# A change to a kernel

A Trainium2 kernel in raw Bass. Each change is traced through the code before it is run; then its result is given, and at the end why.

## The inputs

The reference program's inputs, by name, type and shape:

~~~text
x: float32 [12500, 64]
src: int32 [212500]
dst: int32 [212500]
edge_attr_64: float32 [212500, 64]
edge_weight1: float32 [212500, 1]
L0_gnn_conv1_Wl: float32 [64, 64]
L0_gnn_conv1_bl: float32 [64]
L0_gnn_conv1_Wr: float32 [64, 64]
L0_gnn_mlp_W1: float32 [64, 64]
L0_gnn_mlp_b1: float32 [64]
L0_gnn_mlp_W2: float32 [64, 64]
L0_gnn_mlp_b2: float32 [64]
L0_gnn_conv2_Wl: float32 [64, 64]
L0_gnn_conv2_bl: float32 [64]
L0_gnn_conv2_Wr: float32 [64, 64]
L1_gnn_u: float32 [16, 64]
L1_gnn_W1: float32 [128, 64]
L1_gnn_b1: float32 [64]
L1_gnn_g1: float32 [64]
L1_gnn_be1: float32 [64]
L1_gnn_W2: float32 [128, 64]
L1_gnn_b2: float32 [64]
L1_gnn_g2: float32 [64]
L1_gnn_be2: float32 [64]
L2_gnn_weight: float32 [64, 64]
L2_gnn_h_bias: float32 [64]
L3_gnn_W: float32 [64, 64]
L3_gnn_b: float32 [64]
~~~

## The kernel

This version passes the check below. Parts that the changes do not touch are left out, as marked.

~~~python
import concourse.bass as bass
from concourse import mybir
from contextlib import ExitStack
P = 128
N = 12500
E = 212500
H = 64
NT = -(-N // P)
NP = NT * P
C = 13
GROUPS = -(-E // (P * C))
ITERS = GROUPS // 2
# ... lines 13 to 15 left out
TB = 7
NB = NT // TB
BN = TB * P
# ... lines 19 to 34 left out
EARLY = NB - 1
# ... lines 36 to 38 left out
PART_SCALE = 4096.0
TOP = 16384.0
ROOT_E = 462
COUNT_UNIT = 2.0 ** -9
assert GROUPS == P and NB * TB == NT and NB % 2 == 0 and COARSE * FINE * SPAN == P * FC
W_CONV1, W_MLP1, W_MLP2, W_CONV2, W_L1X, W_L1E, W_L1Z, W_L2, W_L3 = 0, 1, 2, 4, 5, 6, 7, 8, 9
C_BL1, C_B1, C_B2, C_BZ, C_G2, C_BE2 = range(6)
R_B2, R_BL2, R_B1, R_HB, R_B3, R_G1, R_BE1 = range(7)
def gnn_program(nc, x_rows, x_feat, src_idx, dst_idx, src_flat, dst_flat, att, edge_feat, consts, valid, weights,
# ... lines 48 to 50 left out
    ALU, ACT, AX = mybir.AluOpType, mybir.ActivationFunctionType, mybir.AxisListType
    V, S, T = nc.vector, nc.scalar, nc.tensor
    ctx = ExitStack()
    with ctx:
        def sb(name, shape, dt=f32):
            return ctx.enter_context(nc.sbuf_tensor(name, shape, dt))
        def sem(name):
            return ctx.enter_context(nc.semaphore(name))
        def sems(name, n=2):
            return [sem(f"{name}{i}") for i in range(n)]
# ... lines 61 to 82 left out
        ident, iota0 = cst[:, 0, :], cst[:, 1, :]
# ... lines 84 to 86 left out
        ones = sb("ones", [P, P])
        wts = sb("wts", [P, weights.shape[1], H])
# ... lines 89 to 97 left out
        dinv = sb("dinv", [P, NT])
# ... lines 99 to 101 left out
        stats = sb("stats", [H, 2 * NB, 6])
        sta = area[:, 0:2 * BN].rearrange("p (s n) -> p s n", s=2)
        stb = area[:, 2 * BN:4 * BN].rearrange("p (s n) -> p s n", s=2)
        nod = area[:, 4 * BN:4 * BN + 6 * TB * H].rearrange("p (s a t f) -> p s a t f", s=2, a=3, f=H)
        ln = sb("ln", [P, 2, 3, TB])
        eft = sta
# ... lines 108 to 152 left out
        scale = sb("scale", [P, 2, 2])
        chk = sb("chk", [P, 4])
        ok_i = sb("ok_i", [1, 1], i32)
        ident_h = sb("ident_h", [P, 2, P], f16)
# ... lines 157 to 162 stand in the diff
        scaled_in = [emsg[:, 0, :, :], emsg[:, 1, :, :], accum[:, 0, :, :], accum[:, 1, :, :]]
        values_in = [t[:, h, 0:C * H].rearrange("p (c f) -> p c f", f=H) for t in (stb, sta) for h in range(2)]
        def onehots_of(t, kind=f8):
            return t.bitcast(kind).rearrange("p (c w) -> p c w", w=W)
# ... lines 167 to 169 left out
        block_rows = sta[:, 0, :].bitcast(f16).rearrange("p (u t a f) -> p u t a f", u=2, t=TB, a=2)
        FEW = 10
        sums_a, sums_b = wide[:, NT * H:NT * H + FEW * TB * H], area[:, 2 * BN:2 * BN + (NB - FEW) * TB * H]
        need = sb("need", [1, EARLY, EACH])
        reach = sb("reach", [1, GROUPS - BEFORE])
        chk_n = sb("chk_n", [1, 2])
        banks = ctx.enter_context(nc.psum_tensor("banks", [P, 8, 512], f32))
        bank = [banks[:, i, :] for i in range(8)]
# ... lines 178 to 185 left out
        s_dst, s_par, s_att, s_xf, s_deg = sem("dst_in"), sem("params_in"), sem("att_in"), sem("xfeat_in"), sem("deg_moved")
        s_set = sem("constants_set")
        s_pair = sem("edge_weights_in")
        s_lim = sem("setup_steps")
        s_win = sem("windows_known")
        s_gate = sem("gate")
        s_pre = sem("pass_prepared")
        s_shift = s_norm = sem("windows_shifted_or_weights_centred")
        s_pass = sem("pass_done")
        s_table = sem("table_stored")
        s_weighed = sem("onehots_placed")
        def hold(eng, s, value):
            eng.wait_ge(s, value)
            eng.sem_inc(s_gate, 1)
        class Pass:
            def __init__(self, name, gathers=True, sums=True):
# ... lines 202 to 205 left out
                self.onehot = sem(f"{name}_onehot")
                self.summed = sem(f"{name}_summed")
                self.added = sem(f"{name}_added")
# ... lines 209 to 213 left out
        s_emm = sem("edge_product")
        s_eh = sem("edge_act")
        s_esq = sem("edge_squared")
        s_eacc = sems("edge_accumulated")
        s_est = sems("edge_stored")
        s_hl, s_mul = sems("act_loaded", RING), sem("act_scaled")
        s_mad, s_msg = sem("act_shifted"), sem("message")
        s_oh, s_hi, s_lo = sems("message_onehots_moved", RING), sem("message_high"), sem("message_low")
        s_fold = sem("residual_steps")
        s_mean, s_zmean = sem("mean_steps"), sem("z_means")
        b_half, b_heads, b_res = sem("b_x_halves_in"), sem("b_lists_in"), sem("b_rows_in")
        b_find, b_fine, b_tab = sem("b_search_steps"), sem("b_fine_heads_in"), sem("b_fine_table")
        b_raw = sems("b_spans_in")
        b_pre, b_turn, b_ready = sem("b_fields"), sem("b_turned"), sem("b_fields_by_edge")
        b_oh, b_mm, b_ev = sem("b_onehot_steps"), sem("b_products"), sem("b_counts")
        b_st = sems("b_stored")
        b_sum, b_kept = sem("b_conv1_sums"), sem("b_conv1_kept")
        x_mm, x_ev, x_top, y_top = sem("x_products"), sem("x_kept"), sem("x_scale_steps"), sem("y_scale_steps")
        s_ok_in, s_ok = sem("counts_check_steps"), sem("counts_checked")
        h_in = [sems(f"h_slot{u}_half_in") for u in range(2)]
# ... lines 234 to 239 stand in the diff
        class Turns:
            def __init__(self, name, steps, stores=True, of=None):
                self.steps = steps
                self.turn = sems(f"{name}_turn") if of is None else of.turn
                if stores:
                    self.stored = sems(f"{name}_stored") if of is None else of.stored
            def wait(self, eng, i, h, step):
                eng.wait_ge(self.turn[h], i * self.steps + step)
                if eng is nc.scalar or eng is nc.gpsimd:
                    eng.sem_inc(s_gate, 1)
        def done(ins, d, h):
            ins.then_inc(d.turn[h], 1)
        d_conv1, d_z, d_l1, d_l2 = (Turns("d_conv1", 7), Turns("d_z", 3, stores=False), Turns("d_l1", 15),
                                    Turns("d_l2", 13))
        d_norm = Turns("d_norm", 11, of=d_l1)
        d_mlp, d_dense = Turns("d_mlp", 11, stores=False), Turns("d_dense", 20)
        d_conv2 = Turns("d_conv2", 18, of=d_dense)
        DENSE_PERIOD = 120
# ... lines 258 to 265 stand in the diff
            eng.wait_ge(s_win, 1)
            return eng.value_load(span_i[0:1, 0:1], min_val=0, max_val=NP) // W + 1
        def group(t, g):
            return t[bass.ds(g, 1), :, :].rearrange("a p c -> (a p) c")
        def load_lists(sp, n_win, used, edge=False):
# ... lines 271 to 281 left out
        def gather(pool, p, n_win, windows, table, used, before, to=gath):
# ... lines 283 to 312 left out
        def add_windows(dve, p, n_win, before, width=H, weigh=False, scale=None):
# ... lines 314 to 373 left out
        def by_tile(t, b):
            return t[:, bass.ds(b * TB, TB)].rearrange("p (t o) -> p t o", o=1).to_broadcast([P, TB, H])
# ... lines 376 to 379 left out
        def nb(h, j):
            return bank[4 * h + j]
        def nodes(h, j):
            return nb(h, j)[:, 0:TB * H].rearrange("p (t f) -> p t f", t=TB)
        def halves(t, h, lo, hi):
            return [t[lo:hi, h, j * HB:(j + 1) * HB] for j in range(2)]
        def turns(eng, d, steps, place=lambda step: step, period=None, written_out=False):
            period = period or d.steps
            lag = period // 2
            even = [(place(step), 0, 0, step, work) for step, work in steps]
            odd = [(place(step) + lag, 1, 0, step, work) for step, work in steps if place(step) + lag <= period]
            late = [(place(step) + lag - period, 1, 1, step, work) for step, work in steps if place(step) + lag > period]
            def run(i, parts):
                for _, h, back, step, work in sorted(parts, key=lambda part: part[:2]):
                    d.wait(eng, i - back, h, step)
                    ins = work(2 * (i - back) + h, h)
                    if ins is None:
                        eng.sem_inc(d.turn[h], 1)
                    else:
                        done(ins, d, h)
            run(0, even + odd)
            if written_out:
                for i in range(1, DITERS):
                    run(i, even + odd + late)
            else:
                with eng.Fori(1, DITERS) as i:
                    run(i, even + odd + late)
            run(DITERS, late)
        def open_turns(pe, d):
            for h in range(2):
                pe.sem_inc(d.turn[h], 1)
# ... lines 411 to 428 left out
        def node_by_feat(src):
            def work(b, h):
                for t in range(TB):
                    j, at = divmod(t, 4)
                    last = T.matmul(nb(h, 1 + j)[H:P, at * P:(at + 1) * P], nod[:, h, src, t, :], ident,
                                    start=True, stop=True)
                return last
            return work
        def take_feat(b, h):
            S.copy(sta[H:P, h, 0:4 * P], nb(h, 1)[H:P, 0:4 * P])
            return S.copy(sta[H:P, h, 4 * P:BN], nb(h, 2)[H:P, 0:3 * P])
        def times_w(w):
            def work(b, h):
                for t in range(TB):
                    last = T.matmul(nb(h, 3)[:, t * H:(t + 1) * H], sta[H:P, h, t * P:(t + 1) * P], wts[H:P, w, :],
                                    start=True, stop=True)
                return last
            return work
        def sums_to_sta(b, h):
# ... lines 448 to 461 left out
        def ln_scale(to):
            def work(b, h):
                return V.tensor_tensor(nod[:, h, to, :, :], nod[:, h, 1, :, :], over_features(ln[:, h, 1, :]),
                                       ALU.mult)
            return work
        def keep_resid(b, h):
            return S.copy(tiles(resid, b), nod[:, h, 1, :, :])
        def ln_dve(first):
            return [(first, ln_sum), (first + 1, ln_center), (first + 3, ln_var), (first + 5, ln_rstd)]
        def ln_act(first):
            return [(first + 2, ln_square), (first + 4, ln_std)]
        def add_resid(b, h, j=0):
            return V.tensor_tensor(nod[:, h, 1, :, :], nodes(h, j), tiles(resid, b), ALU.add)
# ... lines 475 to 492 left out
        def scale_dve(dve, w, src, s):
            V.tensor_reduce(top[:, w:w + 1], src, AX.XY, ALU.max, apply_absolute_value=True).then_inc(s, 1)
            dve.wait_ge(s, 2)
            V.tensor_reduce(scale[0:1, w, 0:1], bank[7][0:1, 0:P], AX.X, ALU.max).then_inc(s, 1)
# ... lines 497 to 499 left out
            V.reciprocal(scale[0:1, w, 0:1], scale[0:1, w, 1:2]).then_inc(s, 1)
            dve.wait_ge(s, 6)
            V.tensor_copy(scale[:, w, :], bank[7][:, P:P + 2]).then_inc(s, 1)
        def scale_pe(pe, w, s):
            pe.wait_ge(s, 1)
            T.matmul(bank[7][0:1, 0:P], top[:, w:w + 1], ident, start=True, stop=True).then_inc(s, 1)
            pe.wait_ge(s, 5)
            T.matmul(bank[7][:, P:P + 2], ones[0:1, :], scale[0:1, w, :], start=True, stop=True).then_inc(s, 1)
# ... lines 508 to 534 left out
        def coarse_dve(dve):
# ... lines 536 to 549 left out
            V.tensor_reduce(found[:, 0, :], head_cmp, AX.X, ALU.add).then_inc(b_find, 1)
# ... lines 551 to 554 left out
        def fine_dve(dve):
# ... lines 556 to 560 left out
            V.tensor_reduce(found[:, 1, :], fine_cmp, AX.X, ALU.add).then_inc(b_find, 1)
# ... lines 562 to 568 left out
        def fields_dve(dve, b, u, nth):
# ... lines 570 to 585 left out
            V.tensor_reduce(caught[:, bass.ds(b, 1)], r_v, AX.X, ALU.add).then_inc(b_pre, 1)
# ... lines 587 to 612 left out
        def build_pe(pe):
            def turn(b):
# ... lines 615 to 670 left out
        def counts_in(sp, k, each=None):
# ... lines 672 to 687 left out
        def product(pe, k, i, t, to, of, end):
            u, n = t % 2, ND_PAIR // 2 * (DITERS * k + i) + t // 2
            for half in range(2):
                hold(pe, h_in[u][half], 16 * (n + 1))
                for s in range(half * NT // 2, (half + 1) * NT // 2):
                    last = T.matmul(to, tile_in[u].bitcast(f8)[:, s * P:(s + 1) * P],
                                    of[:, s, :, :].rearrange("p a f -> p (a f)"),
                                    start=(s == 0 and end), stop=(s == NT - 1))
                last.then_inc(h_mm[k], 1)
        def times_counts(pe, k, src):
            for i in range(DITERS):
                for t in range(2 * TB):
                    hold(pe, h_red[k - 1], 2 * TB * i + t + 1)
                    to = bank[t % 2][:, 0:2 * H]
                    T.matmul(to, ident_h[:, 1, :], parts[src][:, 2 * TB * i + t, :, :].rearrange("p a f -> p (a f)"),
                             start=True, stop=False)
                    product(pe, k, i, t, to, parts[src], False)
            pe.wait_ge(h_mm[k], 2 * ND_PAIR * DITERS + 4)
            pe.sem_inc(h_mm[k + 1], 4)
        def hop_dve(dve, k, to):
            dve.sem_inc(h_red[k - 1], 2)
            def tile(i, t):
                u, at, b = t % 2, bass.ds(2 * TB * i + t, 1), 4 * (2 * TB * i + t)
                hold(dve, h_mm[k], 2 * (ND_PAIR * i + t) + 6)
                V.tensor_reduce(nod[:, u, 0, 0, :], bank[u][:, 0:2 * H].rearrange("p (a f) -> p f a", a=2),
                                AX.X, ALU.add).then_inc(h_dve[k - 1], 1)
                hold(dve, h_dve[k - 1], b + 1)
                dve.sem_inc(h_red[k - 1], 1)
                V.tensor_scalar(nod[:, u, 1, 0, :], nod[:, u, 0, 0, :], dinv2[:, at], 1.0 / COUNT_UNIT,
                                ALU.mult, ALU.mult).then_inc(h_dve[k - 1], 1)
                hold(dve, h_dve[k - 1], b + 2)
                def part(a):
                    return parts[to][:, at, a, :].rearrange("p t f -> p (t f)")
                V.tensor_copy(part(0), nod[:, u, 1, 0, :]).then_inc(h_dve[k - 1], 1)
                hold(dve, h_dve[k - 1], b + 3)
                V.tensor_tensor(part(1), nod[:, u, 1, 0, :], part(0), ALU.subtract).then_inc(h_dve[k - 1], 1)
            with dve.Fori(0, DITERS) as i:
                for t in range(2 * TB):
# ... lines 726 to 732 stand in the diff
                work(b, 1).then_inc(l_turn, 1)
        def part_load(act, b, j):
            n = NB * b + j
# ... lines 736 to 738 left out
        def high_of_block(k):
            return lambda b, h: V.tensor_copy(block_rows[:, k % 2, :, 0, :], nod[:, h, 0, :, :])
        def low_of_block(k):
            return lambda b, h: V.tensor_tensor(block_rows[:, k % 2, :, 1, :], nod[:, h, 0, :, :],
                                                block_rows[:, k % 2, :, 0, :], ALU.subtract)
        def keep_block(k):
            return lambda b, h: S.copy(parts[0][:, bass.ds(b * TB, TB), :, :], block_rows[:, k % 2, :, :, :])
        def early_act(act, b, k, groups):
# ... lines 747 to 753 stand in the diff
                if k == EARLY:
                    act.wait_ge(f_sc, j + 1)
                    S.copy(tiles(parts_of(1, 0), j), nod[:, j % 2, 0, :, :]).then_inc(f_hi, 1)
        def part_product(pe, b, k, j, last_block=False):
# ... lines 758 to 764 stand in the diff
                    T.matmul(to, ident_h[:, 1, :], parts[0][:, j * TB + t, :, :].rearrange("p a f -> p (a f)"),
                             start=True, stop=False)
                for s in range(TB):
                    last = T.matmul(to, part_in[u].bitcast(f8)[:, t, s * P:(s + 1) * P],
                                    block_rows[:, k % 2, s, :, :].rearrange("p a f -> p (a f)"),
                                    start=(s == 0 and not last_block), stop=(s == TB - 1))
            last.then_inc(c_mm, 1)
        def att_group(pe, q, k, h):
            hold(pe, p_att.added, q + 1)
            hold(pe, p_att.onehot, q + 1)
            pe.wait_ge(p_att.rows_in[h], 16 * C * (k + 1))
# ... lines 776 to 791 stand in the diff
            with pe.Fori(0, EARLY // 2) as i:
                for s in range(2 * EACH):
                    att_group(pe, BEFORE + 2 * EACH * i + s, BEFORE // 2 + EACH * i + s // 2, s % 2)
                    step(2 * i + s // EACH, s // EACH, s % EACH)
            for s in range(EACH - 1):
                q = BEFORE + EACH * (EARLY - 1) + s
                att_group(pe, q, q // 2, q % 2)
                step(EARLY - 1, EARLY - 1, s)
            pe.wait_ge(p_att.summed, GROUPS + RING)
            pe.sem_inc(h_mm[1], 1)
            step(EARLY, EARLY, 0)
            for j in range(NB):
                part_product(pe, EARLY, EARLY, j, last_block=True)
                if j == NB - 2:
                    pe.wait_ge(c_mm, NB * EARLY + j + 3)
# ... lines 807 to 812 stand in the diff
            dve.sem_inc(p_att.added, 2)
            dve.sem_inc(c_ev, 3)
            def place(q, h):
# ... lines 816 to 835 left out
            def part_added(b, j):
                n, u = NB * b + j, j % 2
                hold(dve, c_mm, n + 3)
                hold(dve, c_ev, 2 * n + 3)
                V.tensor_tensor(hop_sums(j), hop_sums(j), hi_lo(u, 1)[:, :, 0, :], ALU.add).then_inc(c_ev, 1)
                hold(dve, c_ev, 2 * n + 4)
# ... lines 842 to 851 stand in the diff
            V.memset(sums_b, 0.0).then_inc(s_pre, 1)
            dve.wait_ge(s_pre, 9)
            with dve.Fori(0, BEFORE // 2) as i:
# ... lines 855 to 857 left out
            with dve.Fori(0, EARLY // 2) as i:
# ... lines 859 to 863 left out
            for s in range(EACH - 1):
                q = BEFORE + EACH * (EARLY - 1) + s
# ... lines 866 to 868 left out
                step(EARLY - 1, EARLY - 1, s)
            step(EARLY, EARLY, 0)
# ... lines 871 to 874 left out
            for j in range(NB):
                part_added(EARLY, j)
                dve.wait_ge(c_ev, 2 * (NB * EARLY + j) + 5)
                if j >= 2:
                    dve.wait_ge(f_lo, j - 1)
                V.scalar_tensor_tensor(nod[:, j % 2, 0, :, :], hop_sums(j), 1.0 / COUNT_UNIT, by_tile(dinv2, j), ALU.mult,
# ... lines 881 to 883 left out
            to_parts(NB - 1)
# ... lines 885 to 890 left out
        def edges_to_sums_sp(sp, n_win, early=False):
# ... lines 892 to 925 left out
        def _(sp):
# ... lines 927 to 934 left out
            for t, src in ((wts[:, :, :], weights), (col[:, :], cols), (row[:, :, :], rows), (val[:, :], valid)):
# ... lines 936 to 948 left out
            with sp.If(ok > 0):
# ... lines 950 to 953 left out
                def store_last(i, h):
                    hold(sp, d_dense.turn[h], i * d_dense.steps + 1)
# ... lines 956 to 964 left out
                back_to_rows(sp)
                edges_to_sums_sp(sp, n_win, early=True)
                counts_in(sp, 1)
# ... lines 968 to 974 stand in the diff
                for h in range(2):
                    store_out(DITERS, h)
                for h in range(2):
                    sp.wait_ge(d_out.stored[h], 16 * DITERS + 16)
# ... lines 979 to 997 left out
        def edges_to_sums_pool(pool, n_win, tables, before, early=False):
# ... lines 999 to 1001 left out
            def scaled(s, k, q):
                hold(pool, s_hl[s], 16 * (k + 1))
                hold(pool, s_msg, q + 1)
                pool.tensor_tensor(scaled_in[s], values_in[s], bn[:, 1:2, :].to_broadcast([P, C, H]), ALU.mult)\
                    .then_inc(s_mul, 1)
            pool.sem_inc(s_mul, RING if early else 2)
            if early:
                with pool.Fori(0, ITERS // 2) as j:
                    for s in range(RING):
                        scaled(s, j, RING * j + s)
            else:
                with pool.Fori(0, n_win) as w:
                    with pool.Fori(0, ITERS) as i:
                        for h in range(2):
                            scaled(h, w * ITERS + i, 2 * (w * ITERS + i) + h)
# ... lines 1017 to 1022 left out
        def _(pool):
            pool.iota(thr[:, :], pattern=[[P * D, BATCHES]], base=0, channel_multiplier=D,
                      allow_small_or_imprecise_dtypes=True).then_inc(s_set, 1)
            pool.memset(ones[:, :], 1.0).then_inc(s_set, 1)
# ... lines 1027 to 1031 left out
            pool.iota(need[:, :, :], pattern=[[BN, EARLY], [0, EACH]], base=BN, channel_multiplier=0,
# ... lines 1033 to 1050 left out
        def _(act):
# ... lines 1052 to 1063 left out
            S.activation(dinv[:, :], dinv2[:, :], ACT.Sqrt).then_inc(s_dg, 1)
# ... lines 1065 to 1101 left out
            def z_silu(b, h):
                return S.activation(sta[0:H, h, :], blk(feat, 0, H, b), ACT.Silu, scale=bnz[:, 2:3], bias=bnz[:, 3:4])
# ... lines 1104 to 1107 left out
            def edges_to_sums_act(n_win, early=False):
# ... lines 1109 to 1147 left out
                turns(act, d_z, [(2, z_to_feat)])
# ... lines 1149 to 1151 left out
                if early:
                    turns(act, d_norm, [(1, silu_in_place), (5, ln_square), (7, ln_std)])
                else:
                    turns(act, d_l1, [(1, z_silu), *ln_act(4), (11, keep_resid), (13, take_feat)])
            n_win = n_windows(act)
            ok = counts_hold(act)
            with act.If(ok > 0):
                turns(act, d_dense, [*ln_act(7), (14, keep_resid), (16, take_feat), (17, sta_to_root)],
                      DENSE_AT.get, DENSE_PERIOD)
                edges_to_sums_act(n_win, early=True)
                with act.Fori(0, EARLY // 2) as i:
                    for k in range(2):
# ... lines 1164 to 1170 stand in the diff
                S.activation(dinv[:, :], dinv2[:, :], ACT.Sqrt).then_inc(s_dg, 1)
                act.wait_ge(s_pass, 2)
                turns(act, d_conv2, [(1, root_to_sta), *ln_act(5), (12, keep_resid), (14, take_feat),
                                     (15, sta_to_root)])
                edges_to_sums_act(n_win)
                act.wait_ge(s_pass, 4)
                turns(act, d_l2, [(1, sums_to_sta), *ln_act(4), (11, keep_resid), (13, keep_hop)])
                for k in range(2):
                    act.wait_ge(s_pass, 5 + k)
                    turns(act, d_hop[k], [(1, sums_to_sta), (5, keep_hop)])
                act.wait_ge(s_pass, 7)
                turns(act, d_hop[2], [(1, sums_to_sta), (6, take_feat), *ln_act(10)])
        @block.tensor
        def _(pe):
            pe.wait_ge(s_set, 6)
            pe.wait_ge(b_find, 3)
            T.matmul(bank[4][:, 0:COARSE], ones[0:COARSE, :], iota_w[0:COARSE, 0, 0:COARSE], start=True, stop=True)\
                .then_inc(b_find, 1)
            pe.wait_ge(s_lim, 3)
            T.matmul(bank[0][:, 0:P], diag[:, :], ident, start=True, stop=True)
            T.matmul(bank[1][:, 0:P], base_f[:, :], ident, start=True, stop=True).then_inc(s_lim, 1)
            pe.wait_ge(s_lim, 8)
            pe.wait_ge(s_set, 6)
            T.matmul(bank[2][:, 0:P], ones[:, :], diag[:, :], start=True, stop=True)
            T.matmul(bank[3][0:1, 0:P], lim[:, 2:3], ident, start=True, stop=True).then_inc(s_lim, 1)
# ... lines 1196 to 1199 left out
            for g in range(NB):
                half, at = divmod(g, NB // 2)
# ... lines 1202 to 1211 left out
            T.matmul(bank[7][0:NT, 0:P], rmean[:, :], ident, start=True, stop=True).then_inc(s_dg, 2)
            pe.wait_ge(s_ok_in, 3)
            T.matmul(bank[6][:, 0:3], ones[:, :], chk[:, 0:3], start=True, stop=True)
            T.matmul(bank[6][0:1, P:2 * P], chk[:, 1:2], ident, start=True, stop=True).then_inc(s_ok_in, 1)
            def mlp_by_feat(b, h):
                for t in range(TB):
                    last = T.matmul(nb(h, t // 4)[0:H, (t % 4) * P:(t % 4 + 1) * P], nod[:, h, 0, t, :], ident,
                                    start=True, stop=True)
                return last
            def mlp_layer(w, to, src):
                def work(b, h):
                    pe.sem_inc(s_gate, 1)
                    for j in range(2):
                        last = T.matmul(nb(h, to + j)[0:H, 0:HB], wts[0:H, w, :], halves(src, h, 0, H)[j],
# ... lines 1226 to 1228 left out
            def mlp_by_node(b, h):
                for t in range(TB):
                    last = T.matmul(nb(h, 2 + t // 4)[:, (t % 4) * P:(t % 4 + 1) * P], sta[0:H, h, t * P:(t + 1) * P],
                                    wxy[0:H, 2:4, :].rearrange("p a f -> p (a f)"), start=True, stop=True)
                return last
            open_turns(pe, d_mlp)
            turns(pe, d_mlp, [(3, mlp_by_feat), (5, mlp_layer(W_MLP1, 2, sta)), (7, mlp_layer(W_MLP2, 0, stb)),
                              (9, mlp_by_node)])
            scale_pe(pe, 1, y_top)
            def conv1(b, h):
                hold(pe, s_mean, 6 * ((b - h) // 2) + 5 + h)
                for j in range(2):
                    last = T.matmul(nb(h, j)[0:H, 0:HB], wts[:, W_CONV1, :], blk(feat, 0, P, b, j),
                                    start=True, stop=True)
                return last
            def mlp1(b, h):
                pe.sem_inc(s_gate, 1)
                for j in range(2):
                    last = T.matmul(nb(h, 2 + j)[0:H, 0:HB], wts[0:H, W_MLP1, :], halves(sta, h, 0, H)[j],
                                    start=True, stop=True)
                return last
            def mlp2(b, h):
                for t in range(TB):
                    T.matmul(nb(h, 2)[:, t * H:(t + 1) * H], stb[0:H, h, t * P:(t + 1) * P], wts[0:H, W_MLP2, :],
                             start=True, stop=True)
                for j in range(2):
                    last = T.matmul(nb(h, j)[:, 0:HB], wts[0:H, W_MLP2:W_MLP2 + 2, :].rearrange("p a f -> p (a f)"),
                                    halves(stb, h, 0, H)[j], start=True, stop=True)
                return last
            def conv2(b, h):
                for t in range(TB):
                    last = T.matmul(nb(h, 0)[:, t * H:(t + 1) * H], sta[:, h, t * P:(t + 1) * P], wts[:, W_CONV2, :],
                                    start=True, stop=True)
                return last
            def dense(k, of, first, last):
                def work(b, h):
                    for t in range(first, last):
                        to = nb(h, t // 4)[:, (t % 4) * P:(t % 4 + 1) * P]
                        if k > 0:
                            T.matmul(to, ident_h[:, 1, :],
                                     of[:, bass.ds(TB * b + t, 1), :, :].rearrange("p t a f -> p (t a f)"),
                                     start=True, stop=False)
                        product(pe, k, (b - h) // 2, TB * h + t, to, of, k == 0)
                return work
            def zlin(b, h):
                hold(pe, s_zmean, b + 1)
                for j in range(2):
                    last = T.matmul(nb(h, j)[0:H, 0:HB], wts[:, W_L1Z, :], blk(feat, 0, P, b, j), start=True, stop=True)
                return last
            def rows_and_product(b, h):
                for t in range(TB):
                    last = T.matmul(nb(h, t // 4)[:, (t % 4) * P:(t % 4 + 1) * P], feat[:, b * BN + t * P:b * BN + (t + 1) * P],
                                    w_norm[:, :, :].rearrange("p a f -> p (a f)"), start=True, stop=True)
                return last
            def edges_to_sums_pe(early=False):
                def add_up(n, src, first, last):
                    for lo, hi in ((0, CA), (CA, C)):
                        ins = T.matmul(bank[n][:, 0:(hi - lo) * H], ones[:, :],
                                       src[:, lo:hi, :].rearrange("p c f -> p (c f)"),
                                       start=first and lo == 0, stop=last and hi == C)
                    return ins
# ... lines 1290 to 1295 stand in the diff
                add_up(4, accum[:, 0, :, :], True, False)
                add_up(5, accum[:, 0, :, :], True, False)
                with pe.Fori(0, ITERS) as i:
# ... lines 1299 to 1331 left out
                open_turns(pe, d_z)
                turns(pe, d_z, [(1, zlin)])
                open_turns(pe, d_l1)
                if early:
                    pe.wait_ge(s_norm, 6)
                    for b in range(NB):
                        d_norm.wait(pe, b // 2, b % 2, 2)
                        done(rows_and_product(b, b % 2), d_norm, b % 2)
                else:
                    turns(pe, d_l1, [(2, feat_by_node), (11, node_by_feat(1)), (14, times_w(W_L2))])
# ... lines 1342 to 1346 left out
            with pe.If(ok > 0):
                pe.wait_ge(y_top, 10)
                pe.sem_inc(h_mm[0], 4)
                open_turns(pe, d_dense)
                turns(pe, d_dense, [(1, dense(0, rows2, 0, 3)), (2, dense(0, rows2, 3, 5)),
                                    (3, dense(0, rows2, 5, TB)), (14, node_by_feat(1)),
                                    (17, times_w(W_L1X))], DENSE_AT.get, DENSE_PERIOD, written_out=True)
# ... lines 1354 to 1362 stand in the diff
                open_turns(pe, d_conv1)
                pe.wait_ge(s_xf, 16)
                turns(pe, d_conv1, [(1, conv1), (3, mlp1), (5, mlp2)])
                pe.wait_ge(s_deg, 64)
                pe.wait_ge(d_conv1.turn[0], DITERS * d_conv1.steps + 1)
                T.matmul(bank[2][:, 0:NT], diag[0:NT, :], ident[0:NT, 0:NT], start=True, stop=True).then_inc(s_dg, 1)
                sum_groups(pe, p_conv2, n_win, lambda h, c: gath[:, h, c, 0:H], gathered(p_conv2))
                open_turns(pe, d_conv2)
                turns(pe, d_conv2, [(3, conv2), (12, node_by_feat(1)), (15, times_w(W_L1X))])
                edges_to_sums_pe()
                open_turns(pe, d_l2)
                turns(pe, d_l2, [(2, feat_by_node)])
                for k in range(3):
                    sum_groups(pe, p_hop[k], n_win, lambda h, c: gath[:, h, c, 0:H], gathered(p_hop[k]))
                    open_turns(pe, d_hop[k])
                    turns(pe, d_hop[k], [(2, feat_by_node)]
                          + ([(5, node_by_feat(1)), (7, times_w(W_L3))] if k == 2 else []))
        @block.vector
        def _(dve):
# ... lines 1382 to 1386 left out
            V.tensor_reduce(diag[:, :], dst_f[:, :, :], AX.X, ALU.min).then_inc(s_lim, 1)
            V.tensor_reduce(base_f[:, :], dst_f[:, :, :], AX.X, ALU.max).then_inc(s_lim, 1)
            dve.wait_ge(s_lim, 4)
            V.tensor_reduce(lim[:, 0:1], bank[0][:, 0:P], AX.X, ALU.min).then_inc(s_lim, 1)
            V.tensor_reduce(lim[:, 1:2], bank[1][:, 0:P], AX.X, ALU.max).then_inc(s_lim, 1)
            dve.wait_ge(s_lim, 6)
            V.tensor_tensor(lim[:, 2:3], lim[:, 1:2], lim[:, 0:1], ALU.subtract).then_inc(s_lim, 1)
            V.tensor_scalar(diag[:, :], ident, lim[:, 0:1], None, ALU.mult).then_inc(s_lim, 1)
# ... lines 1395 to 1397 left out
            V.tensor_reduce(lim[0:1, 3:4], bank[3][0:1, 0:P], AX.X, ALU.max).then_inc(s_lim, 1)
# ... lines 1399 to 1407 left out
            V.tensor_copy(ident_h[:, 0, :], ident)
            V.tensor_scalar(ident_h[:, 1, :], ident, COUNT_UNIT, None, ALU.mult)
# ... lines 1410 to 1415 left out
            dve.wait_ge(x_ev, NB)
# ... lines 1417 to 1421 left out
            V.tensor_scalar(deg_n[:, :], deg_r[:, :], 1.0 / COUNT_UNIT, 1.0, ALU.mult, ALU.add).then_inc(s_dg, 1)
            V.tensor_scalar(rmean[:, :], deg_r[:, :], 1.0 / COUNT_UNIT, 1.0, ALU.mult, ALU.max).then_inc(s_dg, 1)
            V.tensor_reduce(chk[:, 0:1], caught[:, :], AX.X, ALU.add).then_inc(s_ok_in, 1)
            V.tensor_reduce(chk[:, 1:2], caught[:, :], AX.X, ALU.max).then_inc(s_ok_in, 1)
            V.tensor_reduce(chk[:, 2:3], deg_r[:, :], AX.X, ALU.add).then_inc(s_ok_in, 1)
            dve.wait_ge(s_dg, 2)
            V.reciprocal(dinv2[:, :], deg_n[:, :]).then_inc(s_dg, 1)
            V.reciprocal(rmean[:, :], rmean[:, :]).then_inc(s_dg, 1)
# ... lines 1430 to 1436 left out
            V.tensor_reduce(chk[0:1, 3:4], bank[6][0:1, P:2 * P], AX.X, ALU.max).then_inc(s_ok_in, 1)
# ... lines 1438 to 1448 left out
            V.tensor_reduce(chk_n[:, 0:1], reach[:, :], AX.X, ALU.min).then_inc(s_ok_in, 1)
# ... lines 1450 to 1464 left out
            turns(dve, d_mlp, [(1, mlp_mean), (2, mlp_plus), (11, keep_root)])
            for h in range(2):
                dve.wait_ge(d_mlp.turn[h], DITERS * d_mlp.steps + 1)
            scale_dve(dve, 1, y_lin, y_top)
            low_dve(dve, 1, rows2[:, :, 1, :], y_lin, rows2[:, :, 0, :], y_top)
            V.tensor_scalar(by_mean[:, 1, :], rmean[:, :], scale[:, 1, 1:2], 1.0 / COUNT_UNIT, ALU.mult, ALU.mult)\
# ... lines 1471 to 1477 left out
            def means(i):
# ... lines 1479 to 1481 left out
                for h in range(2):
                    rd = blk(rdeg, 0, H, 2 * i + h)
                    hold(dve, s_mean, 6 * i + 1 + h)
                    V.reciprocal(rd, rd).then_inc(s_mean, 1)
# ... lines 1486 to 1488 left out
            def plus_row(d, j, r):
                def work(b, h):
                    stored(dve, d, b, h)
                    return V.tensor_tensor(nod[:, h, 0, :, :], nodes(h, j), row_b(r), ALU.add)
                return work
            def mean_to_sta(b, h):
                return V.tensor_tensor(sta[0:H, h, :], blk(feat, 0, H, b), blk(rdeg, 0, H, b), ALU.mult)
# ... lines 1496 to 1499 left out
            def clear_padding(b, h):
                return V.tensor_tensor(nod[:, h, 0, :, :], nod[:, h, 0, :, :], by_tile(val, b), ALU.mult)
            def both_parts(k):
                def work(b, h):
                    hold(dve, h_mm[k], 2 * TB * (b + 1) + 4)
                    return V.tensor_reduce(nod[:, h, 1, :, :], hi_lo(h, 0).rearrange("p t a f -> p t f a"), AX.X, ALU.add)
                return work
            def to_mean(b, h):
                return V.tensor_tensor(nod[:, h, 1, :, :], nod[:, h, 1, :, :], by_tile(by_mean[:, 1, :], b), ALU.mult)
            def plus_resid(b, h):
                return V.tensor_tensor(nod[:, h, 1, :, :], nod[:, h, 1, :, :], tiles(resid, b), ALU.add)
            def edges_to_sums_dve(n_win, before, early=False):
                V.memset(accum[:, 0, :, :], 0.0).then_inc(s_eacc[0], 1)
                dve.sem_inc(s_eh, RING)
                if early:
                    V.memset(feat[0:H, :], 0.0).then_inc(s_pre, 1)
                    V.tensor_copy(iota_e, iota0).then_inc(s_pre, 1)
                    V.tensor_reduce(top[:, 0:1], row[:, R_G1, :], AX.X, ALU.max, apply_absolute_value=True).then_inc(s_pre, 1)
                    V.tensor_reduce(top[:, 1:2], row[:, R_BE1, :], AX.X, ALU.max, apply_absolute_value=True)\
                        .then_inc(s_pre, 1)
                    dve.wait_ge(s_pre, 4)
                    V.scalar_tensor_tensor(scale[:, 1, 0:1], top[:, 0:1], float(ROOT_E), top[:, 1:2], ALU.mult, ALU.add)\
                        .then_inc(s_pre, 1)
                    dve.wait_ge(s_pre, 5)
# ... lines 1524 to 1531 stand in the diff
                        hold(dve, p_edge.rows_in[h], 16 * C * (i + 1))
                        hold(dve, s_emm, q + 1)
                        hold(dve, s_est[h], 16 * i + 16)
                        hold(dve, s_eacc[1], q + 1)
                        for half, (lo, hi) in enumerate(((0, CA), (CA, C))):
                            last = V.tensor_tensor(
# ... lines 1538 to 1550 left out
                for n in range(2):
                    V.tensor_reduce(bn[:, 2 + n, :], bank[4 + n][:, 0:CA * H].rearrange("p (c f) -> p f c", f=H), AX.X,
# ... lines 1553 to 1561 left out
                V.reciprocal(bn[:, 2, :], bn[:, 2, :]).then_inc(s_bn, 1)
# ... lines 1563 to 1576 left out
                def message_sums():
                    V.tensor_reduce(top[:, 0:1], bn[:, 3, :], AX.X, ALU.max, apply_absolute_value=True).then_inc(s_bn, 1)
# ... lines 1579 to 1584 left out
                    V.reciprocal(scale[:, 0, 0:1], top[:, 0:1]).then_inc(s_bn, 1)
                    V.tensor_scalar(scale[:, 1, 1:2], top[:, 0:1], 1.0 / COUNT_UNIT, None, ALU.mult).then_inc(s_bn, 1)
# ... lines 1587 to 1604 left out
                    def turn(q, s):
# ... lines 1606 to 1645 left out
                for h in range(2):
                    dve.wait_ge(d_z.turn[h], DITERS * d_z.steps + 1)
                V.bn_stats(stats[:, 2 * NB - 1, :], feat[0:H, NP - HB:N]).then_inc(s_bnz, 1)
# ... lines 1649 to 1651 left out
                V.reciprocal(bnz[:, 2:3], bnz[:, 2:3]).then_inc(s_bnz, 1)
# ... lines 1653 to 1658 left out
                def row_sum(b, h):
                    return V.tensor_reduce(ln[:, h, 0, :], hi_lo(h, 0)[:, :, 0, :], AX.X, ALU.add)
# ... lines 1661 to 1671 left out
                if early:
                    dve.wait_ge(s_norm, 6)
                    turns(dve, d_norm, [(3, row_sum), (4, row_center), (6, ln_var), (8, ln_rstd), (9, row_scale),
                                        (10, product_scale), (11, product_bias)])
                else:
# ... lines 1677 to 1683 stand in the diff
                stored(dve, d_l2, b, h)
                return V.tensor_tensor(nod[:, h, 0, :, :], nod[:, h, 1, :, :], by_tile(dinv, b), ALU.mult)
            def plus_self(b, h):
                return V.tensor_tensor(nod[:, h, 1, :, :], nodes(h, 0), tiles(hop, b), ALU.add)
            def next_hop(d):
                def work(b, h):
                    stored(dve, d, b, h)
                    return V.tensor_tensor(nod[:, h, 0, :, :], nod[:, h, 1, :, :], by_tile(dinv2, b), ALU.mult)
                return work
            def last_hop(b, h):
                return V.tensor_tensor(nod[:, h, 1, :, :], nod[:, h, 1, :, :], by_tile(dinv, b), ALU.mult)
# ... lines 1695 to 1706 stand in the diff
            dve.wait_ge(s_dg, 9)
            ok = counts_hold(dve)
            with dve.If(ok > 0):
                turns(dve, d_dense, [(4, both_parts(0)), (5, to_mean), (6, plus_resid), *ln_dve(7), (13, ln_scale(1)),
                                     (19, plus_row(d_dense, 3, R_B1)), (20, clear_padding)],
                      DENSE_AT.get, DENSE_PERIOD)
                dve.wait_ge(s_deg, 32)
                edges_to_sums_dve(n_win, 0, early=True)
                dve.wait_ge(l_turn, L2_STEPS * NB + 1)
# ... lines 1716 to 1723 stand in the diff
                means(0)
                h_rows = plus_row(d_conv1, 2, R_B2)
                def rows_of_blocks(i):
# ... lines 1727 to 1738 left out
                V.reciprocal(dinv2[:, :], deg_n[:, :]).then_inc(s_dg, 1)
# ... lines 1740 to 1742 left out
                turns(dve, d_conv2, [(1, mean_to_sta), (4, add_resid), *ln_dve(5), (11, ln_scale(1)),
                                     (17, plus_row(d_conv2, 3, R_B1)), (18, clear_padding)])
                edges_to_sums_dve(n_win, 2)
                turns(dve, d_l2, [(3, add_resid), *ln_dve(4), (10, ln_scale(1)), (12, first_hop)])
                for k in range(2):
                    add_windows(dve, p_hop[k], n_win, 4 + k)
                    turns(dve, d_hop[k], [(3, plus_self), (4, next_hop(d_hop[k]))])
                add_windows(dve, p_hop[2], n_win, 6)
                turns(dve, d_hop[2], [(3, plus_self), (4, last_hop), (8, lambda b, h: add_resid(b, h, 3)),
                                      (9, plus_bias(R_B3)), *ln_dve(10), (16, result)])
# ... lines 1753 to 1805 left out
~~~

## The check

Each version is built for the chip and then run in the instruction-level simulator with its race detector on. The run must end, and the outputs must be finite and agree with the reference within bounds. A version can fail by a data race, a semaphore race, a deadlock, NaN or inf, wrong values, a read of memory that it has not written, or a refusal by the build. The simulator fills memory that was never written with NaN and refuses most reads of bytes that still belong to an earlier tile.

## Change 1, to the kernel above

~~~diff
--- before.py
+++ after.py
@@ -157,6 +157,7 @@
         tile_in = [flat_of(t)[:, 0:TW] for t in (gath, oneh)]
         parts = [t[:, 0:NT * H].bitcast(f16).rearrange("p (t a f) -> p t a f", a=2, f=H) for t in (wide, feat)]
         eps = sb("eps", [P, 1])
+        w3 = sb("w3", [P, 6])
         msg_oh = [flat_of(oneh)[:, s * C * W // 4:(s + 1) * C * W // 4] for s in range(RING)]
         msg_hi, msg_lo = [[flat_of(gath)[:, (2 * a + h) * C * H // 2:(2 * a + h + 1) * C * H // 2].bitcast(f16)
                            .rearrange("p (c f) -> p c f", f=H) for h in range(2)] for a in range(2)]
@@ -234,6 +235,7 @@
         h_mm, h_red, h_dve = sems("h_product", 3), sems("h_summed", 1), sems("h_steps", 1)
         s_mean_e = sem("edge_sums")
         l_turn = sem("l2_turn")
+        s_w3 = sem("last_weights_scale_steps")
         c_in, c_mm, c_ev = p_hop[0].rows_in, sem("part_product"), sem("part_half_added")
         f_sc, f_hi, f_lo = sem("first_hop_scaled"), sem("first_hop_high"), sem("first_hop_low")
         s_bn, s_bnz, s_dg = sem("bn_steps"), sem("bnz_steps"), sem("degree_steps")
@@ -258,8 +260,8 @@
         DENSE_AT = {1: 1, 2: 21, 3: 41, 4: 51, 5: 52, 6: 53, 7: 54, 8: 55, 9: 56, 10: 57, 11: 58, 12: 59, 13: 60,
                     14: 71, 16: 80, 17: 91, 19: 95, 20: 96}
         d_out = Turns("d_out", 16)
-        LAST_AT = {1: 1, 2: 21, 3: 41, 4: 51, 5: 52, 6: 71, 7: 80, 8: 91, 9: 95, 10: 96, 11: 97, 12: 98, 13: 99, 14: 100,
-                   15: 101, 16: 102}
+        LAST_AT = {1: 1, 2: 21, 3: 41, 4: 51, 5: 52, 6: 53, 7: 54, 8: 55, 9: 56, 10: 57, 11: 58, 12: 59, 13: 60}
+        d_last = Turns("d_last", 13, of=d_out)
         d_hop = [Turns("d_hop0", 5), Turns("d_hop1", 5), d_out]
         block = ctx.enter_context(nc.Block())
         def n_windows(eng):
@@ -726,7 +728,7 @@
                     tile(i, t)
         def parts_of(k, a):
             return parts[k][:, :, a, :]
-        L2_STEPS = 15
+        L2_STEPS = 18
         def l2_steps(eng, b, steps):
             for step, work in steps:
                 hold(eng, l_turn, L2_STEPS * b + step)
@@ -747,7 +749,7 @@
             part_load(act, b, 0)
             part_load(act, b, 1)
             hold(act, p_att.added, groups + 2)
-            l2_steps(act, b, [(1, sums_to_sta), *ln_act(4), (11, keep_resid), (15, keep_block(k))])
+            l2_steps(act, b, [(1, sums_to_sta), *ln_act(4), (11, keep_resid), (13, take_feat), (18, keep_block(k))])
             for j in range(NB):
                 if j + 2 < NB:
                     part_load(act, b, j + 2)
@@ -758,7 +760,7 @@
             n, u = NB * b + j, j % 2
             hold(pe, c_in[u], 16 * (NB // 2 * b + j // 2 + 1))
             hold(pe, c_ev, 2 * n + 1)
-            hold(pe, l_turn, L2_STEPS * b + (16 if last_block else 15))
+            hold(pe, l_turn, L2_STEPS * b + (19 if last_block else 18))
             for t in range(TB):
                 to = two_banks(u, 1)[:, t * P:(t + 1) * P]
                 if last_block:
@@ -776,16 +778,31 @@
             for c in range(C):
                 last = T.matmul(window[h][0:H, :], near[:, h, c, :], oneh[:, h, c, :], start=(c == 0), stop=(c == C - 1))
             last.then_inc(p_att.summed, 1)
+        def parts_at(k, st):
+            if k == EARLY or st < 2:
+                return range(0)
+            if k < EARLY - 1:
+                return range(2 * (st - 2), 2 * (st - 1))
+            return range(3 * (st - 2), 3 * (st - 1)) if st < 4 else range(2 * st - 2, 2 * st)
         def early_pe(pe):
             pe.sem_inc(p_att.summed, RING)
             pe.sem_inc(c_mm, 2)
             pe.sem_inc(l_turn, 1)
+            def rows_by_feat(b, h):
+                hold(pe, c_ev, 2 * NB * b + 3)
+                return node_by_feat(1)(b, h)
+            def last_weights(b, h):
+                for t in range(TB):
+                    last = T.matmul(nb(h, 0)[:, t * H:(t + 1) * H], sta[H:P, h, t * P:(t + 1) * P], wts[H:P, W_L3, :],
+                                    start=True, stop=True)
+                return last
             def step(b, k, st):
                 if st == 0:
                     l2_steps(pe, b, [(2, feat_by_node)])
-                elif st <= NB // 2:
-                    for j in (2 * st - 2, 2 * st - 1):
-                        part_product(pe, b, k, j)
+                if st == 1 or k == EARLY:
+                    l2_steps(pe, b, [(11, rows_by_feat), (14, last_weights)])
+                for j in parts_at(k, st):
+                    part_product(pe, b, k, j)
             with pe.Fori(0, BEFORE // 2) as i:
                 for h in range(2):
                     att_group(pe, 2 * i + h, i, h)
@@ -807,6 +824,9 @@
                     pe.sem_inc(h_mm[1], 3)
             pe.wait_ge(f_lo, NB)
         def early_dve(dve, l2_work):
+            def weighed_rows(b, h):
+                return V.scalar_tensor_tensor(nod[:, h, 0, :, :], nodes(h, 0), w3[:, 4:5], by_tile(dinv, b), ALU.mult, ALU.mult)
+            dve.wait_ge(s_w3, 8)
             V.memset(feat[0:H, :], 0.0).then_inc(s_pre, 1)
             V.tensor_copy(iota_p, iota0).then_inc(s_pre, 1)
             dve.wait_ge(s_pre, 7)
@@ -842,10 +862,11 @@
                 V.tensor_tensor(hop_sums(j), hop_sums(j), hi_lo(u, 1)[:, :, 1, :], ALU.add).then_inc(c_ev, 1)
             def step(b, k, st):
                 if st == 0:
-                    l2_steps(dve, b, [*l2_work, (13, high_of_block(k)), (14, low_of_block(k))])
-                elif st <= NB // 2:
-                    for j in (2 * st - 2, 2 * st - 1):
-                        part_added(b, j)
+                    l2_steps(dve, b, l2_work)
+                if st == 1 or k == EARLY:
+                    l2_steps(dve, b, [(15, weighed_rows), (16, high_of_block(k)), (17, low_of_block(k))])
+                for j in parts_at(k, st):
+                    part_added(b, j)
             for q in range(2):
                 place(q, q)
             V.memset(sums_a, 0.0).then_inc(s_pre, 1)
@@ -968,7 +989,7 @@
                 for h in range(2):
                     sp.sem_inc(d_out.stored[h], 16)
                 def store_out(i, h):
-                    hold(sp, d_out.turn[h], i * d_out.steps + 1)
+                    hold(sp, d_last.turn[h], i * d_last.steps + 1)
                     sp.dma_start(out[bass.ds((2 * i - 2 + h) * BN, BN), :].rearrange("(t p) f -> p t f", p=P),
                                  nod[:, h, 0, :, :]).then_inc(d_out.stored[h], 16)
                 counts_in(sp, 2, each=store_out)
@@ -1164,7 +1185,7 @@
                         early_act(act, 2 * i + k, k, BEFORE + EACH * (2 * i + k))
                 early_act(act, EARLY - 1, EARLY - 1, BEFORE + EACH * (EARLY - 1))
                 early_act(act, EARLY, EARLY, GROUPS)
-                turns(act, d_out, [(7, take_feat), *ln_act(10)], LAST_AT.get, DENSE_PERIOD)
+                turns(act, d_last, ln_act(7), LAST_AT.get, DENSE_PERIOD)
             with act.Else():
                 turns(act, d_conv1, [(2, relu(sta, 0, C_BL1)), (4, relu(stb, 2, C_B1)), (6, h_to_root)])
                 act.wait_ge(s_dg, 12)
@@ -1290,6 +1311,11 @@
                 if early:
                     pe.wait_ge(s_norm, 4)
                     T.matmul(bank[7][:, 0:H], diag[H:P, :], wts[H:P, W_L2, :], start=True, stop=True).then_inc(s_norm, 1)
+                    pe.wait_ge(s_norm, 6)
+                    pe.wait_ge(s_w3, 1)
+                    T.matmul(bank[7][0:1, H:2 * H], w3[H:P, 0:1], ident[H:P, H:P], start=True, stop=True).then_inc(s_w3, 1)
+                    pe.wait_ge(s_w3, 5)
+                    T.matmul(bank[7][:, P:P + 2], ones[0:1, :], w3[0:1, 2:4], start=True, stop=True).then_inc(s_w3, 1)
                 pe.wait_ge(s_eacc[0], 1)
                 pe.wait_ge(s_pair, 32)
                 pe.sem_inc(s_eacc[1], 2)
@@ -1354,9 +1380,9 @@
                 edges_to_sums_pe(early=True)
                 times_counts(pe, 1, 1)
                 pe.wait_ge(h_dve[0], H_STEPS[0])
-                open_turns(pe, d_out)
-                turns(pe, d_out, [(1, dense(2, parts[0], 0, 3)), (2, dense(2, parts[0], 3, 5)),
-                                  (3, dense(2, parts[0], 5, TB)), (6, node_by_feat(1)), (8, times_w(W_L3))],
+                open_turns(pe, d_last)
+                turns(pe, d_last, [(1, dense(2, parts[0], 0, 3)), (2, dense(2, parts[0], 3, 5)),
+                                  (3, dense(2, parts[0], 5, TB))],
                       LAST_AT.get, DENSE_PERIOD, written_out=True)
             with pe.Else():
                 sum_groups(pe, p_conv1, n_win, lambda h, c: gath[:, h, c, :], gathered(p_conv1), width=P)
@@ -1524,8 +1550,19 @@
                     for lo in (0, H):
                         V.tensor_scalar(diag[H:P, lo:lo + H], ident[H:P, H:P], 1.0 / H, None, ALU.subtract).then_inc(s_norm, 1)
                         V.tensor_copy(w_norm[lo:lo + H, 0, :], ident[lo:lo + H, lo:lo + H]).then_inc(s_norm, 1)
+                    V.tensor_reduce(w3[H:P, 0:1], wts[H:P, W_L3, :], AX.X, ALU.max, apply_absolute_value=True)\
+                        .then_inc(s_w3, 1)
                     dve.wait_ge(s_norm, 5)
                     V.tensor_copy(w_norm[:, 1, :], bank[7][:, 0:H]).then_inc(s_norm, 1)
+                    dve.wait_ge(s_w3, 2)
+                    V.tensor_reduce(w3[0:1, 1:2], bank[7][0:1, H:2 * H], AX.X, ALU.max).then_inc(s_w3, 1)
+                    dve.wait_ge(s_w3, 3)
+                    V.tensor_scalar(w3[0:1, 3:4], w3[0:1, 1:2], 1e-30, 8.0 / PART_SCALE, ALU.max, ALU.mult).then_inc(s_w3, 1)
+                    dve.wait_ge(s_w3, 4)
+                    V.reciprocal(w3[0:1, 2:3], w3[0:1, 3:4]).then_inc(s_w3, 1)
+                    dve.wait_ge(s_w3, 6)
+                    V.tensor_copy(w3[:, 4:5], bank[7][:, P:P + 1]).then_inc(s_w3, 1)
+                    V.tensor_scalar(w3[:, 5:6], bank[7][:, P + 1:P + 2], 1.0 / COUNT_UNIT, None, ALU.mult).then_inc(s_w3, 1)
                 with dve.Fori(0, ITERS) as i:
                     for h in range(2):
                         q = 2 * i + h
@@ -1677,7 +1714,7 @@
                     turns(dve, d_l1, [(3, add_resid), *ln_dve(4), (10, ln_scale(1)), (15, plus_row(d_l1, 3, R_HB))])
                 dve.wait_ge(s_att, 16)
                 if early:
-                    early_dve(dve, [(3, add_resid), *ln_dve(4), (10, ln_scale(1)), (11, scaled)])
+                    early_dve(dve, [(3, add_resid), *ln_dve(4), (10, ln_scale(1))])
                 else:
                     add_windows(dve, p_att, n_win, before + 1, weigh=True)
             def first_hop(b, h):
@@ -1695,12 +1732,9 @@
             def result(b, h):
                 stored(dve, d_hop[2], b, h)
                 return ln_scale(0)(b, h)
-            def scaled(b, h):
-                return V.scalar_tensor_tensor(nod[:, h, 0, :, :], nod[:, h, 1, :, :], PART_SCALE, by_tile(dinv, b),
-                                              ALU.mult, ALU.mult)
             def last_scaled(b, h):
-                return V.scalar_tensor_tensor(nod[:, h, 1, :, :], nod[:, h, 1, :, :], 1.0 / (PART_SCALE * COUNT_UNIT),
-                                              by_tile(dinv, b), ALU.mult, ALU.mult)
+                return V.scalar_tensor_tensor(nod[:, h, 1, :, :], nod[:, h, 1, :, :], w3[:, 5:6], by_tile(dinv, b), ALU.mult,
+                                              ALU.mult)
             def result_d(b, h):
                 stored(dve, d_out, b, h)
                 return ln_scale(0)(b, h)
@@ -1716,8 +1750,8 @@
                 fold_bias(R_B3)
                 dve.wait_ge(s_fold, 3)
                 hop_dve(dve, 1, 0)
-                turns(dve, d_out, [(4, both_parts(2)), (5, last_scaled), (9, lambda b, h: add_resid(b, h, 3)),
-                                   *ln_dve(10), (16, result_d)], LAST_AT.get, DENSE_PERIOD)
+                turns(dve, d_last, [(4, both_parts(2)), (5, last_scaled), (6, plus_resid), *ln_dve(7), (13, result_d)],
+                      LAST_AT.get, DENSE_PERIOD)
             with dve.Else():
                 add_windows(dve, p_conv1, n_win, 0, width=P)
                 dve.wait_ge(s_deg, 48)
~~~

### Trace

1. Hunks in order.
- New SBUF tile `w3` [128, 6] fp32 and new semaphore `s_w3`.
- `LAST_AT` is cut to 13 steps. `d_last` has 13 steps and shares `turn` and `stored` with `d_out`.
- `L2_STEPS` goes from 15 to 18 on `l_turn`.
- `early_act` adds `take_feat` at 13 (banks 5, 6 to `sta[H:P, 1]`) and moves `keep_block` to 18.
- `part_product` waits for `l_turn` 18 or 19.
- New `parts_at`, `rows_by_feat` (11, banks 5, 6, `c_ev`) and `last_weights` (14, bank 4).
- `early_dve` adds `weighed_rows` (15), moves high and low to 16 and 17, and waits for `s_w3` 8.
- `store_out` counts 13 per turn.
- Act, PE and DVE move their last phase to `d_last` and drop W_L3 there.
- PE adds two matmuls into bank 7. DVE adds six `w3` instructions.
- `scaled` is removed, and `last_scaled` uses `w3[:, 5:6]`.

2. `s_w3` count. DVE reduce gives 1. PE waits `s_norm` 6 and `s_w3` 1, its matmul gives 2. DVE waits 2, reduce gives 3, then waits 3 (4) and waits 4 (5). PE waits 5 and gives 6. DVE waits 6 and two instructions give 7 and 8. The only later wait is `dve.wait_ge(s_w3, 8)`, so no wait targets 7. Bank 7: the first new matmul follows `s_norm` 6, the copy out of `bank[7][:, 0:H]`. The second follows the reduce through 3 to 5. Each `w3` column is written before its read: column 0 on partitions 64 to 127, columns 2 and 3 on partition 0. The matmul has `w3[H:P, 0:1]` and `ident[H:P, H:P]` both on partitions 64 to 127, giving [1, 64]. The chain is ordered.

3. `l_turn` for one block. `l2_steps` holds `18b + step` and increments once. PE opens with 1. Owners are: 1 act, 2 PE, 3 to 5 DVE, 6 act, 7 DVE, 8 act, 9 and 10 DVE, 13 act, 14 PE, 15 to 17 DVE, 18 act. Step 11 has two owners, act `keep_resid` and PE `rows_by_feat`, and step 12 has none. Both fire at 11 and raise the count to 13. Nobody waits for 12, and `take_feat` waits for 13, which needs both. The block totals 18 increments, and 18·14 + 1 = 253 matches `L2_STEPS * NB + 1`.

4. `parts_at`, with NB = 14 and EARLY = 13. `EACH` is left out. For k < 12, st = 2 gives 0, 1 and st = 8 gives 12, 13, so the loop needs EACH ≥ 9. The old code reached `st = NB // 2 = 7` inside `range(EACH - 1)`, which also gives EACH ≥ 9. For k = 12: st 2 gives 0 to 2, st 3 gives 3 to 5, st 4 gives 6, 7, and st 7 gives 12, 13. All 14 parts are covered by st = 7. PE and DVE share the function. For k = 13 the range is empty and the explicit loop remains.

5. Can steps 11 and 14 at st = 1 lock with the attention groups? PE order is group, step 2, group, steps 11 and 14, group, parts. DVE runs 3 to 10 at st 0, then group work, then 15 to 17. The DVE group work needs the PE group that PE issues before step 11, and step 11 needs DVE step 10, issued before that group work. Act's 13 precedes its `part_load` calls for j ≥ 2. Loads 0 and 1 of block b precede its step 1 and depend only on block b − 1. No cycle appears in the printed lines. The bodies of `place` and `part_load` are left out.

6. Banks 5 and 6. `two_banks` and `hi_lo` are left out. With `hi_lo(h, 0)` matching `nb(h, t // 4)` in `dense`, `(u, 1)` names banks 4u + 1 and 4u + 2, which are 5 and 6 for odd j. `rows_by_feat` holds `c_ev ≥ 28b + 3`. Here `c_ev` opens at 3 and gains 2 per part, so 28b + 3 means every part of block b − 1 has been added: 3 for b = 0, 367 for b = 13. `take_feat` then reads the banks at 13. `part_product` waits for 18b + 18, which follows step 17, so its writes come after that read. Both directions are closed.

7. Bank 4. `add_resid` reads it at step 3, `last_weights` writes 448 columns at 14, and `weighed_rows` reads it at 15. The next `feat_by_node` waits for 18(b + 1) + 2. The Trainium skill (PSUM — Partial Sum Buffer) states that a matmul with the start flag clears bits and not data, so seven single matmuls in one bank keep each other's results.

8. `sta[H:P, 1, :]` is new in this phase. `sta` is `area[0:1792]` per partition, so half 1 is columns 896 to 1791. `block_rows` is `sta[:, 0, :]`, columns 0 to 895, and `sums_b` starts at 1792. Neither overlaps. `take_feat` writes all 896 columns before `last_weights` reads them, and the next write is 17 steps later. `values_in[3]` is also `sta[:, 1]`, read by Pool in the message pass. That pass ends before `d_z` and `d_norm`, which act runs before `early_act`. The placement of `near`, `window` and `part_in` is left out.

9. `nod[:, 1, 0]` is written at 15 and read at 16 and 17, as with `scaled`. The removed `scaled` held only its turn at 11. `nod[:, 1, 1]` is read by act and PE at 11, and its next writer, step 3 of the next block, comes later.

10. `d_last`. With period 120 and lag 60, odd steps have place + 60 ≤ 120 for every step, including 60 + 60 = 120, so `late` is empty. PE steps 1 to 3 return None and increment directly, while `both_parts` holds `h_mm[2] ≥ 14(b + 1) + 4`. The owners are PE 1 to 3, DVE 4 to 8, act 9, DVE 10, act 11, DVE 12 and 13, which totals 13. PE's next turn waits for 13i + 1, after the bank read at 4. `store_out` waits for the same value, after `result_d`. On PE, even 41 precedes odd 61, so the tiles stay in order 0 to 13. On DVE, even 51 to 60 precede odd 111 to 120. The removed steps 6 to 9 carried only their own turns, and the residual add returns as `plus_resid`.

11. Values. W_L3 acts on features and the hops act on nodes, so they commute. With m = max|W3|, `w3[3] = 8m/4096` and `w3[4] = 512/m`, while `w3[5] = w3[3]/COUNT_UNIT`. The product of columns 4 and 5 is 1/COUNT_UNIT, the same as the old 4096 · 1/(4096 · COUNT_UNIT). For fp16 range, a layer-normed row has norm about 8 and a weight column has norm at most 8m. Then |y| ≤ 64m, and the scaled value is at most 32768 · dinv, below 65504. Later hops divide by degree. The high and low split keeps precision.

12. Operands. Each DVE instruction has at most one PSUM tensor input. `weighed_rows` reads PSUM, an fp32 pointer scalar and `dinv`, all from partition 0. The SBUF growth is 24 bytes. One semaphore is added, and the full count cannot be formed because parts are left out.

13. No fault follows from the printed lines. The riskiest new access is `rows_by_feat` writing banks 5 and 6, which the odd part products also use. It is closed by `hold(pe, c_ev, 2 * NB * b + 3)` on one side and `hold(pe, l_turn, L2_STEPS * b + ... 18)` on the other. Remaining risk lies in the unprinted buffer placement and the semaphore budget. The version should pass.

Verdict before the run: it passes the check (chance of passing: 72 in 100).

### Result

The version passed the check. It also gave the right result on a Trainium2 chip.

## Why change 1 passed

A near version failed with a data race:

~~~text
PsumBankConflict: PSUM bank conflict (core 0): DVE READ(banks) and the earlier PE WRITE(banks) both use PSUM bank 7, partitions 0-31, and nothing orders them: the earlier instruction is PE instruction #22979 and engine DVE is only synchronized with PE instructions through #22978.
Prior Instruction I-19938 :  PE Matmult wait:S[last_weights_scale_steps]>=1 out=[dt.float32@banks_set+3648:[[4096, 1], [1, 64]]] in=[dt.float32@cst_set+16448:[[256, 64], [1, 64]], dt.float32@w3_set+384:[[6, 64], [1, 1]]] start_tensor_calc=True stop_tensor_calc=True tile_size=(64, 32) tile_position=(64, 0)  update:S[last_weights_scale_steps]++1
[cut]
~~~

From that version to this one:

~~~diff
--- before.py
+++ after.py
@@ -1312,4 +1312,5 @@
                     pe.wait_ge(s_norm, 4)
                     T.matmul(bank[7][:, 0:H], diag[H:P, :], wts[H:P, W_L2, :], start=True, stop=True).then_inc(s_norm, 1)
+                    pe.wait_ge(s_norm, 6)
                     pe.wait_ge(s_w3, 1)
                     T.matmul(bank[7][0:1, H:2 * H], w3[H:P, 0:1], ident[H:P, H:P], start=True, stop=True).then_inc(s_w3, 1)
~~~

The tightest place is bank 7. The new matmul writes `bank[7][0:1, H:2 * H]`, and VectorE runs `V.tensor_copy(w_norm[:, 1, :], bank[7][:, 0:H])` in the same stretch. The columns are disjoint, 64 to 127 against 0 to 63, but bank and quadrant are shared.

The rule comes from the Trainium skill (PSUM — Partial Sum Buffer), and the message agrees: two engines on one bank and one 32-partition quadrant must be ordered, whatever the columns.

`s_norm` reaches 4 from four VectorE instructions, 5 from the `W_L2` matmul and 6 from that copy. So `pe.wait_ge(s_norm, 6)` holds the write until the copy has completed.

The near version lacks that line. I-19938 waits only for `last_weights_scale_steps` at 1, raised by a reduce issued before the copy. Its output offset 3648 is 7·512 + 64, the new matmul. The read is cut from the message. The printed lines identify it: the copy waits for `s_norm` 5 only, and it is the one VectorE read of bank 7 between the reduce that raises `s_w3` to 1 and the wait for `s_w3` 2. The PE matmul printed just before I-19938 is the `W_L2` one, which fits #22978. By the skill such an overlap raises `PSUM_COLLISION`; no run of the near version on a chip is shown.

The later bank 7 accesses in this stretch are chained by `s_w3` values 2, 5 and 6.

The trace in hindsight. Step 2 decided it: it placed the first new matmul after `s_norm` 6, the copy out of `bank[7][:, 0:H]`. The counts hold: 18 increments per block (act 6, DVE 9, PE 3), 253, 367, 32768.

Step 13 ranked banks 5 and 6 as the riskiest access, while the near version's failure lies in bank 7, closed in one sentence of step 2.

Resting on left-out lines: step 4 (`EACH`), step 5 (`place`, `part_load`), step 6 (`two_banks`, `hi_lo` inferred), step 7 (`feat_by_node`) and step 8 (end of the message pass, placement of `near`, `window`, `part_in`). The pass settles the semaphore budget, and the runs showed no overlap or deadlock.

To carry over. When a change adds a small matmul into free columns of a PSUM bank already in use, list the other engines' accesses to that bank and quadrant. Check that PE's waits before the matmul cover the last of these accesses on each engine, directly or through a later value that follows it, and not only the matmul's own input.
